# Two-layer graph network block in raw Bass: completion semaphores for the constant fills, and the waits on them

A Trainium2 kernel in raw Bass, reviewed for correctness before it was run.

## The reference

~~~python
import numpy as np
import jax
import jax.numpy as jnp
def _softmax(x, axis=-1):
    return jax.nn.softmax(x, axis=axis)
def _gelu(x):
    return jax.nn.gelu(x, approximate=True)
def _silu(x):
    return jax.nn.silu(x)
def _sigmoid(x):
    return jax.nn.sigmoid(x)
def _layernorm(x, axis=-1, eps=1e-05):
    m = jnp.mean(x, axis=axis, keepdims=True)
    v = jnp.var(x, axis=axis, keepdims=True)
    return (x - m) / jnp.sqrt(v + eps)
def _scatter_add(tgt, idx, src, axis=0):
    return tgt.at[idx].add(src)
def _segment_sum(src, seg, n):
    return jax.ops.segment_sum(src, seg, n)
kernel_name = 'mk_adj_preln_d2_adj_r2_f254b9'
def setup_inputs(seed: int=0):
    np.random.seed(seed)
    _w = jnp.asarray
    def _rec_inputs():
        import jax
        import jax.numpy as jnp
        _gk = jax.random.key(seed)
        x = -0.0005207 + 1.001 * jax.random.normal(jax.random.fold_in(_gk, 1), (2048, 256), jnp.float32)
        _a = jax.random.bernoulli(jax.random.fold_in(_gk, 2), 0.00195312, (2048, 2048))
        _a = jnp.logical_or(_a, jnp.eye(2048, dtype=bool))
        _af = _a.astype(jnp.float32)
        _af = _af * jax.random.uniform(jax.random.fold_in(_gk, 3), (2048, 2048), jnp.float32, 0.05, 1)
        adj = _af
        return (x, adj)
    x, adj = _rec_inputs()
    def _L0_gnn_setup():
        import jax, jax.numpy as jnp
        import numpy as np
        N, D_IN, D_ATTN, STEPS, P_NUC, TAU = (2048, 256, 64, 2, 0.9, 1.0)
        LN_EPS = 1e-05
        def _xavier(key, shape):
            fan_in, fan_out = (shape[-2], shape[-1])
            lim = np.sqrt(6.0 / (fan_in + fan_out))
            return jax.random.uniform(key, shape, jnp.float32, -lim, lim)
        def _adj_from_feats(Xa, W1, W2, W3):
            Q = Xa @ W1
            K = Xa @ W3
            logits = Q @ W2 @ K.T / TAU
            idx = jnp.argsort(-logits, axis=1)
            vals = jnp.take_along_axis(logits, idx, axis=1)
            csum = jnp.cumsum(jax.nn.softmax(vals, axis=1), axis=1)
            k_i = jnp.sum(csum < P_NUC, axis=1) + 1
            ranks = jnp.arange(logits.shape[1])[None, :]
            keep_sorted = ranks < k_i[:, None]
            inv = jnp.argsort(idx, axis=1)
            keep = jnp.take_along_axis(keep_sorted, inv, axis=1)
            masked = jnp.where(keep, logits, -jnp.inf)
            return jax.nn.softmax(masked, axis=1)
        key = jax.random.key(seed)
        ks = jax.random.split(key, 9)
        return {'X': jax.random.normal(ks[0], (N, D_IN), jnp.float32), 'S': jax.random.uniform(ks[1], (N, N), jnp.float32), 'W1': _xavier(ks[2], (D_IN, D_ATTN)), 'W2': _xavier(ks[3], (D_ATTN, D_ATTN)), 'W3': _xavier(ks[4], (D_IN, D_ATTN)), 'U1': _xavier(ks[5], (STEPS, D_IN, D_IN)), 'U2': _xavier(ks[6], (STEPS, D_IN, D_IN)), 'U3': _xavier(ks[7], (STEPS, D_IN, D_IN)), 'gamma': jnp.ones((D_IN,), jnp.float32), 'beta': jnp.zeros((D_IN,), jnp.float32)}
    _L0_gnn_all = _L0_gnn_setup()
    _L0_gnn_in = {k: v for k, v in _L0_gnn_all.items() if k in ('W1', 'W2', 'W3', 'U1', 'U2', 'U3', 'gamma', 'beta')}
    del _L0_gnn_all
    def _L1_gnn_setup():
        import jax, jax.numpy as jnp
        import numpy as np
        N = 3072
        D_IN = 256
        D_OUT = 256
        DENSITY = 0.005
        key = jax.random.key(seed)
        ks = jax.random.split(key, 12)
        x = jax.random.normal(ks[0], (N, D_IN), dtype=jnp.float32)
        adj_a = (jax.random.uniform(ks[1], (N, N)) < DENSITY).astype(jnp.float32)
        adj_b = (jax.random.uniform(ks[2], (N, N)) < DENSITY).astype(jnp.float32)
        W_sa = jax.random.normal(ks[3], (D_IN, D_OUT), dtype=jnp.float32) * (1.414 / np.sqrt(D_IN + D_OUT))
        a_sa = jax.random.normal(ks[4], (1, 2 * D_OUT), dtype=jnp.float32) * (1.414 / np.sqrt(1 + 2 * D_OUT))
        stdv = 1.0 / np.sqrt(D_OUT)
        W_gcnb = jax.random.uniform(ks[5], (D_IN, D_OUT), minval=-stdv, maxval=stdv, dtype=jnp.float32)
        b_gcnb = jax.random.uniform(ks[6], (D_OUT,), minval=-stdv, maxval=stdv, dtype=jnp.float32)
        s = 1.0 / np.sqrt(2 * D_IN)
        Wa = jax.random.uniform(ks[7], (1, 2 * D_IN), minval=-s, maxval=s, dtype=jnp.float32)
        ba = jax.random.uniform(ks[8], (1,), minval=-s, maxval=s, dtype=jnp.float32)
        Wb = jax.random.uniform(ks[9], (1, 2 * D_IN), minval=-s, maxval=s, dtype=jnp.float32)
        bb = jax.random.uniform(ks[10], (1,), minval=-s, maxval=s, dtype=jnp.float32)
        return {'x': x, 'adj_a': adj_a, 'adj_b': adj_b, 'W_sa': W_sa, 'a_sa': a_sa, 'W_gcnb': W_gcnb, 'b_gcnb': b_gcnb, 'Wa': Wa, 'ba': ba, 'Wb': Wb, 'bb': bb}
    _L1_gnn_all = _L1_gnn_setup()
    _L1_gnn_in = {k: v for k, v in _L1_gnn_all.items() if k in ('W_sa', 'a_sa', 'W_gcnb', 'b_gcnb', 'Wa', 'ba', 'Wb', 'bb')}
    del _L1_gnn_all
    return {'x': x, 'adj': adj, 'L0_gnn_W1': _L0_gnn_in['W1'], 'L0_gnn_W2': _L0_gnn_in['W2'], 'L0_gnn_W3': _L0_gnn_in['W3'], 'L0_gnn_U1': _L0_gnn_in['U1'], 'L0_gnn_U2': _L0_gnn_in['U2'], 'L0_gnn_U3': _L0_gnn_in['U3'], 'L0_gnn_gamma': _L0_gnn_in['gamma'], 'L0_gnn_beta': _L0_gnn_in['beta'], 'L1_gnn_W_sa': _L1_gnn_in['W_sa'], 'L1_gnn_a_sa': _L1_gnn_in['a_sa'], 'L1_gnn_W_gcnb': _L1_gnn_in['W_gcnb'], 'L1_gnn_b_gcnb': _L1_gnn_in['b_gcnb'], 'L1_gnn_Wa': _L1_gnn_in['Wa'], 'L1_gnn_ba': _L1_gnn_in['ba'], 'L1_gnn_Wb': _L1_gnn_in['Wb'], 'L1_gnn_bb': _L1_gnn_in['bb']}
def reference(x, adj, L0_gnn_W1, L0_gnn_W2, L0_gnn_W3, L0_gnn_U1, L0_gnn_U2, L0_gnn_U3, L0_gnn_gamma, L0_gnn_beta, L1_gnn_W_sa, L1_gnn_a_sa, L1_gnn_W_gcnb, L1_gnn_b_gcnb, L1_gnn_Wa, L1_gnn_ba, L1_gnn_Wb, L1_gnn_bb):
    import jax
    import jax.numpy as jnp
    def _L0_gnn_ref(X, S, W1, W2, W3, U1, U2, U3, gamma, beta):
        import jax, jax.numpy as jnp
        import numpy as np
        N, D_IN, D_ATTN, STEPS, P_NUC, TAU = (2048, 256, 64, 2, 0.9, 1.0)
        LN_EPS = 1e-05
        def _xavier(key, shape):
            fan_in, fan_out = (shape[-2], shape[-1])
            lim = np.sqrt(6.0 / (fan_in + fan_out))
            return jax.random.uniform(key, shape, jnp.float32, -lim, lim)
        def _adj_from_feats(Xa, W1, W2, W3):
            Q = Xa @ W1
            K = Xa @ W3
            logits = Q @ W2 @ K.T / TAU
            idx = jnp.argsort(-logits, axis=1)
            vals = jnp.take_along_axis(logits, idx, axis=1)
            csum = jnp.cumsum(jax.nn.softmax(vals, axis=1), axis=1)
            k_i = jnp.sum(csum < P_NUC, axis=1) + 1
            ranks = jnp.arange(logits.shape[1])[None, :]
            keep_sorted = ranks < k_i[:, None]
            inv = jnp.argsort(idx, axis=1)
            keep = jnp.take_along_axis(keep_sorted, inv, axis=1)
            masked = jnp.where(keep, logits, -jnp.inf)
            return jax.nn.softmax(masked, axis=1)
        n = X.shape[0]
        S = S + jnp.eye(n, dtype=X.dtype)
        Rf = S / jnp.clip(S.sum(axis=1, keepdims=True), 1e-12)
        Rb = S / jnp.clip(S.sum(axis=0), 1e-12)[:, None]
        Xf, Xb, Xa = (X, X, X)
        Z = jnp.zeros_like(X)
        for s in range(STEPS):
            A = _adj_from_feats(Xa, W1, W2, W3)
            Xf = Rf @ Xf
            Xb = Rb @ Xb
            Xa = A @ Xa
            Z = Z + (Xf @ U1[s] + Xb @ U2[s] + Xa @ U3[s])
        Y = X + Z
        mu = Y.mean(axis=-1, keepdims=True)
        var = Y.var(axis=-1, keepdims=True)
        return (Y - mu) / jnp.sqrt(var + LN_EPS) * gamma + beta
    def _L1_gnn_ref(x, adj_a, adj_b, W_sa, a_sa, W_gcnb, b_gcnb, Wa, ba, Wb, bb):
        import jax, jax.numpy as jnp
        import numpy as np
        N = 3072
        D_IN = 256
        D_OUT = 256
        DENSITY = 0.005
        type_sum_a = adj_a @ x
        type_sum_b = adj_b @ x
        attn_a = jax.nn.sigmoid(jnp.concatenate([type_sum_a, x], axis=1) @ Wa.T + ba)
        attn_b = jax.nn.sigmoid(jnp.concatenate([type_sum_b, x], axis=1) @ Wb.T + bb)
        h = x @ W_sa
        Hd = h.shape[1]
        s_left = h @ a_sa[0, :Hd]
        s_right = h @ a_sa[0, Hd:]
        scores = s_left[:, None] + s_right[None, :]
        e = jnp.where(adj_a != 0, jnp.exp(-jax.nn.leaky_relu(scores, 0.01)), 0.0)
        attn = e / (jnp.sum(e, axis=1, keepdims=True) + 1e-05)
        x_a = attn @ h
        x_b = adj_b @ (x @ W_gcnb) + b_gcnb
        return jax.nn.sigmoid(attn_a * x_a + attn_b * x_b)
    h = jnp.maximum(_layernorm(x, axis=-1), 0.0)
    x = x + _L0_gnn_ref(h, adj, L0_gnn_W1, L0_gnn_W2, L0_gnn_W3, L0_gnn_U1, L0_gnn_U2, L0_gnn_U3, L0_gnn_gamma, L0_gnn_beta)
    h = jnp.maximum(_layernorm(x, axis=-1), 0.0)
    x = x + _L1_gnn_ref(h, adj, adj, L1_gnn_W_sa, L1_gnn_a_sa, L1_gnn_W_gcnb, L1_gnn_b_gcnb, L1_gnn_Wa, L1_gnn_ba, L1_gnn_Wb, L1_gnn_bb)
    return x
_drawn_inputs = setup_inputs
def setup_inputs(seed=0):
    import zlib
    import numpy as np
    out = dict(_drawn_inputs(seed))
    spreads = {'L0_gnn_gamma': (1.0, 0.2), 'L0_gnn_beta': (0.0, 0.1)}
    factors = {'L1_gnn_a_sa': 8.0, 'L1_gnn_b_gcnb': 8.0, 'L1_gnn_Wa': 8.0, 'L1_gnn_Wb': 3.602}
    for name, (base, spread) in spreads.items():
        noise = np.random.default_rng([zlib.crc32(name.encode()), seed]).standard_normal(out[name].shape)
        drawn = base * np.exp(spread * noise) if base else spread * noise
        out[name] = jnp.asarray(drawn.astype(out[name].dtype))
    for name, factor in factors.items():
        out[name] = (out[name] * factor).astype(out[name].dtype)
    return out
~~~

## The kernel before

This version failed with a semaphore race:

~~~text
SemaphoreRace: Pool (I-161) waits for semaphore $112 constants_set >= 2, which can be met by Pool (I-157) (incremented it to 1), Pool (I-158) (incremented it to 2) and also by Pool (I-157) (incremented it to 1), DVE (I-608) (incremented it to 3): on hardware the wait may pass after either.
~~~

~~~python
import math
import numpy as np
import concourse.bass as bass
from concourse import mybir
from contextlib import ExitStack
def gnn_block_program(nc, x_d, adjt_d, w1t_d, w2_d, w3_d, u1_d, u2_d, u3_d, gamma_d, beta_d,
                      wsa_d, asa_d, wg_d, bg_d, wgate_d, ba_d, bb_d, ident_d, out_d):
    F32 = mybir.dt.float32
    F16 = mybir.dt.float16
    ALU = mybir.AluOpType
    ACT = mybir.ActivationFunctionType
    AX = mybir.AxisListType
    P = 128
    N, D = x_d.shape
    NT = N // P
    KD = D // P
    DA = w2_d.shape[0]
    NP = NT // 2
    CH = 512
    NCH = N // CH
    LN_EPS = 1e-5
    P_NUC = 0.9
    SQK = 64.0
    LSCALE = 1.0 / (SQK * SQK)
    FLOOR = (1.0 - P_NUC) / N
    WIDTH = -math.log(FLOOR)
    PASSES = 22
    ctx = ExitStack()
    with ctx:
        def sb(name, shape, dt=F32):
            return ctx.enter_context(nc.sbuf_tensor(name, shape, dt))
        def ps(name, shape):
            return ctx.enter_context(nc.psum_tensor(name, shape, F32))
        def sem(name):
            return ctx.enter_context(nc.semaphore(name))
        ident = sb("ident", [P, P])
        ones = sb("ones", [P, P])
        w1t = sb("w1t", [DA, D])
        w22 = sb("w22", [DA, 2 * DA])
        w33 = sb("w33", [P, KD, 2 * DA])
        w12 = sb("w12", [P, KD, 2 * DA])
        u12a = sb("u12a", [P, KD, 2 * D])
        u12b = sb("u12b", [P, KD, 2 * D])
        u3 = sb("u3", [P, KD, 2 * D])
        gamma = sb("gamma", [P, D])
        beta = sb("beta", [P, D])
        wsg = sb("wsg", [P, KD, D + 4])
        wg = sb("wg", [P, KD, D])
        asa = sb("asa", [P, 2 * D])
        bg = sb("bg", [P, D])
        bab = sb("bab", [P, 2])
        xc = sb("xc", [P, NT, D + 2])
        xt = sb("xt", [P, KD, N])
        qs = sb("qs", [P, N], F16)
        kh = sb("kh", [P, N], F16)
        kl = sb("kl", [P, N], F16)
        ew = sb("ew", [P, 2, N])
        em = sb("em", [P, N])
        emt = sb("emt", [P, NT, P])
        adjb = sb("adjb", [P, 2, N])
        cacc = sb("cacc", [P, NT, P // 2])
        pst = sb("pst", [P, D + 1])
        pair_t = sb("pair_t", [P, 2, KD, P])
        ptt = pair_t[:, 0, :, :]
        xst = sb("xst", [P, D])
        xtt = pair_t[:, 1, :, :]
        z = sb("z", [P, NT, D])
        pu2 = sb("pu2", [P, NT, D])
        g = sb("g", [P, NT, 2 * D])
        r3 = sb("r3", [P, NT, D])
        stats = sb("stats", [P, NT, 6])
        mv = sb("mv", [P, NT, 2])
        rstd = sb("rstd", [P, NT])
        nmr = sb("nmr", [P, NT])
        tn = sb("tn", [P, NT])
        half = sb("half", [P, NT])
        rinv = sb("rinv", [P, NT])
        cinv = sb("cinv", [P, NT])
        nmax = sb("nmax", [P, 2])
        nbias = sb("nbias", [P, 2])
        zsum = sb("zsum", [P, 2])
        target = sb("target", [P, 1])
        lo = sb("lo", [P, 1])
        probe = sb("probe", [P, 1])
        hit = sb("hit", [P, 1])
        mass = sb("mass", [P, 1])
        den = sb("den", [P, 1])
        dinv = sb("dinv", [P, 2])
        junk = em[:, 0:N // 2].bitcast(F16)
        w = pair_t[:, :, :, :].rearrange("p a k n -> p (a k n)")
        sl = sb("sl", [P, NT])
        sr = sb("sr", [P, NT])
        ga = sb("ga", [P, NT, 2])
        gz = sb("gz", [P, 2])
        ge = sb("ge", [P, 2])
        fe = u12a[:, 0, :].rearrange("p (a n) -> p a n", a=2)
        fin = u12a[:, 1, :].rearrange("p (a n) -> p a n", a=2)
        pL = ps("pL", [P, N])
        pT = [ps("pT0", [P, CH]), ps("pT1", [P, CH])]
        pS = ps("pS", [P, CH])
        pA = ps("pA", [P, CH])
        s_wts = sem("weights_loaded")
        s_x = sem("x_loaded")
        s_x2 = sem("x_loaded_again")
        s_adj = [sem("adj_loaded0"), sem("adj_loaded1")]
        s_adjf = [sem("adj_used0"), sem("adj_used1")]
        s_csum = [sem("adj_summed0"), sem("adj_summed1")]
        s_out = sem("out_stored")
        s_dve = sem("dve_chain")
        s_pool = sem("pool_chain")
        s_ms = sem("constants_set")
        s_var = sem("variance_ready")
        s_pow = sem("rsqrt_guess_ready")
        s_nrm = sem("norm_ready")
        s_xc = sem("x_normed")
        s_w12p = sem("w12_product")
        s_w12 = sem("w12_ready")
        s_tp = [sem("transposed0"), sem("transposed1")]
        s_te = [sem("transpose_copied0"), sem("transpose_copied1")]
        s_xtc = sem("xt_ready")
        s_qp = [sem("qk_product0"), sem("qk_product1")]
        s_qe = [sem("qk_split0"), sem("qk_split1")]
        s_qh = [sem("qk_high0"), sem("qk_high1")]
        s_L = sem("logits_ready")
        s_max = sem("max_ready")
        s_e = sem("exp_ready")
        s_em = sem("kept_ready")
        s_emu = sem("kept_transposed")
        s_et = sem("kept_columns_copied")
        s_A = sem("attention_product")
        s_Ae = sem("attention_copied")
        s_S = sem("adjacency_product")
        s_Se = sem("adjacency_copied")
        s_pt = sem("p_transposed")
        s_ptc = sem("p_columns_copied")
        s_PU = sem("p_u_products")
        s_PUe = sem("p_u_products_read")
        s_at = sem("ax_transposed")
        s_atc = sem("ax_columns_copied")
        s_AU = sem("ax_u3_product")
        s_AUe = sem("ax_u3_product_read")
        s_h1 = sem("h1_ready")
        s_m = sem("h_products")
        s_me = sem("h_products_read")
        s_gs = sem("g_scaled")
        s_diag = sem("diag_ready")
        s_slb = sem("s_left_spread")
        s_slc = sem("s_left_copied")
        s_sco = sem("scores_ready")
        s_lr = sem("leaky_ready")
        s_ex = sem("edge_exp_ready")
        s_mk = sem("edge_weights_ready")
        s_mku = sem("edge_weights_used")
        s_xa = sem("xa_product")
        s_xb = sem("xb_product")
        s_rd = sem("products_read")
        s_gz = sem("gate_logits")
        s_ge = sem("gate_exp")
        s_y = sem("y_ready")
        s_ye = sem("y_exp")
        s_fin = sem("out_tile_ready")
        edge = em
        sco = ew[:, 0, :]
        lrb = ew[:, 1, :]
        slb = g[:, :, :].rearrange("p t n -> p (t n)")[:, NT * 2 * D - N:]
        h257 = g[:, :, :].rearrange("p t n -> p (t n)")[:, 0:NT * (D + 1)].rearrange("p (t n) -> p t n", t=NT)
        xgate = xc
        WTS = 16 * 21
        block = ctx.enter_context(nc.Block())
        @block.sync
        def _(sp):
            sp.dma_start(r3[:, :, :], x_d.rearrange("(t p) n -> p t n", p=P)).then_inc(s_x, 16)
            loads = [(ident[:, :], ident_d), (w1t[:, :], w1t_d),
                     (w22[:, 0:DA], w2_d), (w22[:, DA:2 * DA], w2_d),
                     (w33[:, :, 0:DA], w3_d.rearrange("(k p) n -> p k n", p=P)),
                     (w33[:, :, DA:2 * DA], w3_d.rearrange("(k p) n -> p k n", p=P)),
                     (gamma[:, :], gamma_d.partition_broadcast(P)), (beta[:, :], beta_d.partition_broadcast(P)),
                     (wsg[:, :, 0:D], wsa_d.rearrange("(k p) n -> p k n", p=P)),
                     (wsg[:, :, D:D + 4], wgate_d.rearrange("(k p) n -> p k n", p=P)),
                     (wg[:, :, :], wg_d.rearrange("(k p) n -> p k n", p=P)),
                     (asa[:, :], asa_d.partition_broadcast(P)), (bg[:, :], bg_d.partition_broadcast(P)),
                     (bab[:, 0:1], ba_d.partition_broadcast(P)), (bab[:, 1:2], bb_d.partition_broadcast(P))]
            for s in range(2):
                for dst, c, u_d in ((u12a if s == 0 else u12b, 0, u1_d), (u12a if s == 0 else u12b, 1, u2_d), (u3, s, u3_d)):
                    loads.append((dst[:, :, c * D:(c + 1) * D], u_d[s, :, :].rearrange("(k p) n -> p k n", p=P)))
            for dst, src in loads:
                sp.dma_start(dst, src).then_inc(s_wts, 16)
            assert 16 * len(loads) == WTS
            def adj_pair(sweep, q):
                for b in range(2):
                    if sweep > 0:
                        sp.wait_ge(s_adjf[b], NP * sweep + q)
                    else:
                        sp.wait_ge(s_adjf[b], q)
                    if sweep == 0:
                        sp.wait_ge(s_csum[b], q)
                    elif sweep == 1 and isinstance(q, int):
                        sp.wait_ge(s_csum[b], NP)
                    sp.dma_start(adjb[:, b, :], adjt_d[bass.ds(2 * q + b, 1), :, :].rearrange("a p n -> p (a n)")
                                 ).then_inc(s_adj[b], 16)
            with sp.Fori(0, NP) as q:
                adj_pair(0, q)
            adj_pair(1, 0)
            with sp.Fori(1, NP) as q:
                adj_pair(1, q)
            with sp.Fori(0, NP) as q:
                adj_pair(2, q)
        @block.gpsimd
        def _(pool):
            pool.memset(ones[:, :], 1.0).then_inc(s_ms, 1)
            pool.memset(half[:, :], -0.5).then_inc(s_ms, 1)
            pool.memset(cacc[:, :, :], 0.0).then_inc(s_pool, 1)
            pool.wait_ge(s_ms, 2)
            def rsqrt_guess(n):
                pool.wait_ge(s_var, n + 1)
                pool.tensor_tensor(rstd[:, :], tn[:, :], half[:, :], ALU.pow).then_inc(s_pow, 1)
            rsqrt_guess(0)
            with pool.Fori(0, NP) as q:
                for b in range(2):
                    pool.wait_ge(s_adj[b], 16 * q + 16)
                    blk = adjb[:, b, :].rearrange("p (t h i) -> p t h i", h=2, i=P // 2)
                    pool.wait_ge(s_pool, 4 * q + 2 * b + 1)
                    pool.tensor_tensor(cacc[:, :, :], cacc[:, :, :], blk[:, :, 0, :], ALU.add).then_inc(s_pool, 1)
                    pool.wait_ge(s_pool, 4 * q + 2 * b + 2)
                    pool.tensor_tensor(cacc[:, :, :], cacc[:, :, :], blk[:, :, 1, :], ALU.add).then_inc(s_pool, 1)
                    pool.wait_ge(s_pool, 4 * q + 2 * b + 3)
                    pool.nop().then_inc(s_csum[b], 1)
            rsqrt_guess(1)
            pool.wait_ge(s_A, NT)
            pool.wait_ge(s_PUe, NT)
            pool.dma_start(xc[:, :, 0:D], x_d.rearrange("(t p) n -> p t n", p=P)).then_inc(s_x2, 16)
            rsqrt_guess(2)
            pool.wait_ge(s_slc, 1)
            pool.wait_ge(s_me, NT)
            with pool.Fori(0, NT) as t:
                pool.wait_ge(s_lr, t)
                pool.tensor_tensor(sco.rearrange("p (t i) -> p t i", i=P),
                                   slb[:, bass.ds(t * P, P)].rearrange("p (a i) -> p a i", a=1).to_broadcast([P, NT, P]),
                                   sr[:, :].rearrange("p (t a) -> p t a", a=1).to_broadcast([P, NT, P]),
                                   ALU.add).then_inc(s_sco, 1)
        @block.scalar
        def _(act):
            def rows(t):
                return bass.ds(t * P, P)
            act.wait_ge(s_x, 16)
            act.wait_ge(s_nrm, 1)
            for t in range(NT):
                act.activation(xc[:, t, 0:D], r3[:, t, :], ACT.Relu, bias=nmr[:, t:t + 1],
                               scale=rstd[:, t:t + 1]).then_inc(s_xc, 1)
            for k in range(KD):
                act.wait_ge(s_w12p, k + 1)
                act.activation(w12[:, k, :], pS[:, k * P:(k + 1) * P], ACT.Copy).then_inc(s_w12, 1)
            def xt_copies(s):
                for n in range(KD * NCH):
                    b = n % 2
                    act.wait_ge(s_tp[b], 4 * s + n // 2 + 1)
                    act.activation(xt[:, n % KD, (n // KD) * CH:(n // KD + 1) * CH], pT[b][:, :], ACT.Copy).then_inc(s_te[b], 1)
            def qk_high(s):
                for n in range(NCH):
                    for b, dst in ((0, qs), (1, kh)):
                        act.wait_ge(s_qp[b], NCH * s + n + 1)
                        act.activation(dst[:, n * CH:(n + 1) * CH], pT[b][:, :], ACT.Copy, scale=SQK).then_inc(s_qh[b], 1)
            def exps(s, t, b):
                act.wait_ge(s_max, s * NT + t + 1)
                if s > 0 or not isinstance(t, int) or t >= 2:
                    act.wait_ge(s_em, s * NT + t - 1)
                act.activation(ew[:, b, :], pL[:, :], ACT.Exp, bias=nbias[:, b:b + 1], scale=LSCALE,
                               accum_out=zsum[:, b:b + 1]).then_inc(s_e, 1)
            def tile(s, t, b, more):
                if more:
                    exps(s, t + 1, 1 - b)
                if s == 0:
                    act.wait_ge(s_pt, t + 1)
                    act.activation(ptt[:, :, :], pS[:, 0:KD * P], ACT.Copy).then_inc(s_ptc, 1)
                for q in range(NCH):
                    act.wait_ge(s_emu, NCH * (s * NT + t) + q + 1)
                    if q == 0:
                        act.wait_ge(s_A, s * NT + t)
                    act.activation(emt[:, 4 * q:4 * q + 4, :], pT[q % 2][:, :], ACT.Copy).then_inc(s_et, 1)
                if s == 0:
                    act.wait_ge(s_A, t + 1)
                    act.activation(xst[:, :], pA[:, 0:D], ACT.Copy, scale=dinv[:, b:b + 1]).then_inc(s_Ae, 1)
                    act.wait_ge(s_at, t + 1)
                    act.activation(xtt[:, :, :], pA[:, 0:KD * P], ACT.Copy).then_inc(s_atc, 1)
                    act.activation(xt[:, :, rows(t)], pA[:, 0:KD * P].rearrange("p (k i) -> p k i", k=KD), ACT.Copy).then_inc(s_atc, 1)
            for s in range(2):
                if s == 0:
                    xt_copies(s)
                qk_high(s)
                exps(s, 0, 0)
                if s == 0:
                    tile(s, 0, 0, True)
                    tile(s, 1, 1, True)
                    with act.Fori(1, NP - 1) as q:
                        for b in range(2):
                            tile(s, 2 * q + b, b, True)
                else:
                    with act.Fori(0, NP - 1) as q:
                        for b in range(2):
                            tile(s, 2 * q + b, b, True)
                tile(s, NT - 2, 0, True)
                tile(s, NT - 1, 1, False)
            act.wait_ge(s_nrm, 2)
            for t in range(NT):
                act.activation(r3[:, t, :], pu2[:, t, :], ACT.Relu, bias=nmr[:, t:t + 1],
                               scale=rstd[:, t:t + 1]).then_inc(s_h1, 1)
            xt_copies(1)
            act.wait_ge(s_slb, NT)
            act.activation(slb[:, :], pL[:, :], ACT.Copy).then_inc(s_slc, 1)
            with act.Fori(0, NT) as t:
                act.wait_ge(s_lr, t + 1)
                act.activation(lrb, lrb, ACT.Exp, scale=-1.0).then_inc(s_ex, 1)
                act.wait_ge(s_gz, t + 1)
                act.activation(ge[:, :], gz[:, :], ACT.Exp, scale=-1.0).then_inc(s_ge, 1)
                act.wait_ge(s_y, t + 1)
                act.activation(fe[:, 0, :], fe[:, 1, :], ACT.Exp, scale=-1.0).then_inc(s_ye, 1)
                act.wait_ge(s_fin, t + 1)
                act.dma_start(out_d[bass.ds(t * P, P), :], fin[:, 0, :]).then_inc(s_out, 16)
                act.wait_ge(s_out, 16 * t + 16)
            act.wait_ge(s_out, 16 * NT)
        @block.vector
        def _(dve):
            link_base = [0]
            link_n = [0]
            def link(ins):
                link_n[0] += 1
                ins.then_inc(s_dve, 1)
                dve.wait_ge(s_dve, link_base[0] + link_n[0])
            def loop(lo_, hi_, body, links):
                start = link_base[0] + link_n[0]
                with dve.Fori(lo_, hi_) as q:
                    link_base[0] = start + (q - lo_) * links
                    link_n[0] = 0
                    body(q)
                    assert link_n[0] == links, (link_n[0], links)
                link_base[0] = start + (hi_ - lo_) * links
                link_n[0] = 0
            def norm(n, src):
                for t in range(NT):
                    ins = dve.bn_stats(stats[:, t, :], src[:, t, 0:D])
                link(ins)
                for t in range(NT):
                    ins = dve.bn_aggr(mv[:, t, :], stats[:, t, :])
                link(ins)
                dve.tensor_scalar(tn[:, :], mv[:, :, 1], LN_EPS, None, ALU.add).then_inc(s_var, 1)
                dve.wait_ge(s_pow, n + 1)
                link(dve.tensor_tensor(nmr[:, :], rstd[:, :], rstd[:, :], ALU.mult))
                link(dve.tensor_tensor(nmr[:, :], nmr[:, :], tn[:, :], ALU.mult))
                link(dve.tensor_scalar(nmr[:, :], nmr[:, :], -0.5, 1.5, ALU.mult, ALU.add))
                link(dve.tensor_tensor(rstd[:, :], rstd[:, :], nmr[:, :], ALU.mult))
                link(dve.scalar_tensor_tensor(nmr[:, :], mv[:, :, 0], -1.0, rstd[:, :], ALU.mult, ALU.mult))
            dve.memset(xc[:, :, D:D + 1], 1.0).then_inc(s_ms, 1)
            dve.wait_ge(s_x, 16)
            norm(0, r3)
            dve.nop().then_inc(s_nrm, 1)
            def qk_low(s):
                for n in range(NCH):
                    cols = slice(n * CH, (n + 1) * CH)
                    dve.wait_ge(s_qh[0], NCH * s + n + 1)
                    dve.scalar_tensor_tensor(qs[DA:P, cols], pT[0][DA:P, :], SQK, qs[DA:P, cols],
                                             ALU.mult, ALU.subtract).then_inc(s_qe[0], 1)
                    dve.wait_ge(s_qh[1], NCH * s + n + 1)
                    dve.scalar_tensor_tensor(kl[:, cols], pT[1][:, :], SQK, kh[:, cols],
                                             ALU.mult, ALU.subtract).then_inc(s_qe[1], 1)
            def row_max(s, t, b):
                dve.wait_ge(s_L, s * NT + t + 1)
                link(dve.tensor_reduce(nmax[:, b:b + 1], pL[:, :], AX.X, ALU.max))
                dve.tensor_scalar(nbias[:, b:b + 1], nmax[:, b:b + 1], -LSCALE, None, ALU.mult).then_inc(s_max, 1)
            def threshold(s, t, b):
                dve.wait_ge(s_e, s * NT + t + 1)
                dve.wait_ge(s_emu, NCH * (s * NT + t))
                dve.tensor_scalar(target[:, :], zsum[:, b:b + 1], P_NUC, None, ALU.mult)
                dve.tensor_scalar(probe[:, :], zsum[:, b:b + 1], FLOOR * math.exp(WIDTH / 2), None, ALU.mult)
                link(dve.tensor_scalar(lo[:, :], zsum[:, b:b + 1], FLOOR, None, ALU.mult))
                for n in range(PASSES):
                    link(dve.scalar_tensor_tensor(junk[:, :], ew[:, b, :], probe[:, :], ew[:, b, :],
                                                  ALU.is_ge, ALU.mult, accum_out=mass[:, :]))
                    link(dve.scalar_tensor_tensor(hit[:, :], mass[:, :], target[:, :], probe[:, :], ALU.is_ge, ALU.mult))
                    dve.tensor_scalar(probe[:, :], hit[:, :], lo[:, :], math.exp(WIDTH / 2 ** (n + 2)), ALU.max, ALU.mult)
                    link(dve.tensor_tensor(lo[:, :], hit[:, :], lo[:, :], ALU.max))
            def tile(s, t, b, more):
                if more:
                    row_max(s, t + 1, 1 - b)
                if s == 0:
                    dve.wait_ge(s_S, t + 1)
                    dve.wait_ge(s_pt, t)
                    dve.tensor_tensor(pst[:, :], pS[:, 0:D + 1], xc[:, bass.ds(t, 1), 0:D + 1].rearrange("p a n -> p (a n)"),
                                      ALU.add).then_inc(s_Se, 1)
                    dve.wait_ge(s_Se, t + 1)
                    link(dve.tensor_scalar(den[:, :], pst[:, D:D + 1], 1e-12, None, ALU.max))
                    link(dve.reciprocal(rinv[:, bass.ds(t, 1)], den[:, :]))
                else:
                    dve.wait_ge(s_S, NT + t + 1)
                    gt = g[:, bass.ds(t, 1), :].rearrange("p a n -> p (a n)")
                    zt = z[:, bass.ds(t, 1), :].rearrange("p a n -> p (a n)")
                    pt = pu2[:, bass.ds(t, 1), :].rearrange("p a n -> p (a n)")
                    ins = dve.tensor_tensor(w[:, :], pS[:, :], gt, ALU.add)
                    ins.then_inc(s_Se, 1)
                    dve.wait_ge(s_Se, NT + t + 1)
                    link(dve.scalar_tensor_tensor(zt, w[:, 0:D], rinv[:, bass.ds(t, 1)], zt, ALU.mult, ALU.add))
                    link(dve.tensor_tensor(w[:, 0:D], w[:, D:2 * D], pt, ALU.add))
                    link(dve.scalar_tensor_tensor(zt, w[:, 0:D], cinv[:, bass.ds(t, 1)], zt, ALU.mult, ALU.add))
                threshold(s, t, b)
                dve.scalar_tensor_tensor(em[:, :], ew[:, b, :], lo[:, :], ew[:, b, :], ALU.is_ge, ALU.mult,
                                         accum_out=den[:, :]).then_inc(s_em, 1)
                dve.wait_ge(s_em, s * NT + t + 1)
                link(dve.reciprocal(dinv[:, b:b + 1], den[:, :]))
                if s == 0:
                    dve.wait_ge(s_PU, t + 1)
                    xrow = xc[:, bass.ds(t, 1), 0:D].rearrange("p a n -> p (a n)")
                    zt = z[:, bass.ds(t, 1), :].rearrange("p a n -> p (a n)")
                    rt = rinv[:, bass.ds(t, 1)]
                    dve.scalar_tensor_tensor(zt, pT[0][:, 0:D], rt, xrow, ALU.mult, ALU.add)
                    dve.tensor_copy(pu2[:, bass.ds(t, 1), :].rearrange("p a n -> p (a n)"), pT[0][:, D:2 * D])
                    dve.tensor_scalar(g[:, bass.ds(t, 1), 0:D].rearrange("p a n -> p (a n)"), pT[1][:, 0:D], rt, None, ALU.mult)
                    dve.tensor_copy(g[:, bass.ds(t, 1), D:2 * D].rearrange("p a n -> p (a n)"), pT[1][:, D:2 * D]).then_inc(s_PUe, 1)
                    dve.wait_ge(s_PUe, t + 1)
                    dve.wait_ge(s_AU, t + 1)
                    dve.tensor_tensor(zt, pT[0][:, 0:D], zt, ALU.add)
                    dve.tensor_copy(r3[:, bass.ds(t, 1), :].rearrange("p a n -> p (a n)"), pT[0][:, D:2 * D]).then_inc(s_AUe, 1)
                    dve.wait_ge(s_AUe, t + 1)
                else:
                    dve.wait_ge(s_A, NT + t + 1)
                    zt = z[:, bass.ds(t, 1), :].rearrange("p a n -> p (a n)")
                    dve.scalar_tensor_tensor(zt, pA[:, 0:D], dinv[:, b:b + 1], zt, ALU.mult, ALU.add).then_inc(s_Ae, 1)
                    dve.wait_ge(s_Ae, NT + t + 1)
            per_tile = {0: 1 + 2 + 1 + 3 * PASSES + 1, 1: 1 + 3 + 1 + 3 * PASSES + 1}
            for s in range(2):
                qk_low(s)
                row_max(s, 0, 0)
                def pair(q):
                    for b in range(2):
                        tile(s, 2 * q + b, b, True)
                loop(0, NP - 1, pair, 2 * per_tile[s])
                tile(s, NT - 2, 0, True)
                tile(s, NT - 1, 1, False)
                if s == 0:
                    dve.wait_ge(s_pool, 2 * NT + 1)
                    link(dve.tensor_reduce(cinv[:, :], cacc[:, :, :], AX.X, ALU.add))
                    link(dve.tensor_scalar(cinv[:, :], cinv[:, :], 1.0, 1e-12, ALU.add, ALU.max))
                    link(dve.reciprocal(cinv[:, :], cinv[:, :]))
                    dve.tensor_tensor(g[:, :, D:2 * D], g[:, :, D:2 * D],
                                      cinv[:, :].rearrange("p (t a) -> p t a", a=1).to_broadcast([P, NT, D]),
                                      ALU.mult).then_inc(s_gs, 1)
            norm(1, z)
            dve.wait_ge(s_x2, 16)
            for t in range(NT):
                ins = dve.tensor_scalar(z[:, t, :], z[:, t, :], rstd[:, t:t + 1], nmr[:, t:t + 1], ALU.mult, ALU.add)
            link(ins)
            link(dve.tensor_tensor(z[:, :, :], z[:, :, :], gamma[:, :].rearrange("p (a n) -> p a n", a=1).to_broadcast([P, NT, D]), ALU.mult))
            link(dve.tensor_tensor(z[:, :, :], z[:, :, :], beta[:, :].rearrange("p (a n) -> p a n", a=1).to_broadcast([P, NT, D]), ALU.add))
            link(dve.tensor_tensor(pu2[:, :, :], z[:, :, :], xc[:, :, 0:D], ALU.add))
            norm(2, pu2)
            dve.nop().then_inc(s_nrm, 1)
            dve.memset(h257[:, :, D:D + 1], 1.0).then_inc(s_ms, 1)
            for t in range(NT):
                dve.wait_ge(s_m, t + 1)
                dve.tensor_copy(h257[:, t, 0:D], pT[0][:, 0:D])
                dve.tensor_copy(xgate[:, t, D:D + 2], pT[0][:, D:D + 2])
                dve.tensor_copy(ga[:, t, :], pT[0][:, D + 2:D + 4])
                link(dve.tensor_copy(xgate[:, t, 0:D], pT[1][:, 0:D]))
                dve.scalar_tensor_tensor(w[:, 0:D], h257[:, t, 0:D], 1.0, asa[:, 0:D], ALU.mult, ALU.mult,
                                         accum_out=sl[:, t:t + 1])
                link(dve.scalar_tensor_tensor(w[:, D:2 * D], h257[:, t, 0:D], 1.0, asa[:, D:2 * D], ALU.mult, ALU.mult,
                                              accum_out=sr[:, t:t + 1]))
                dve.nop().then_inc(s_me, 1)
            for t in range(NT):
                if t >= 2:
                    dve.wait_ge(s_slb, t - 1)
                dve.tensor_scalar(emt[:, t % 2, :], ident[:, :], sl[:, t:t + 1], None, ALU.mult).then_inc(s_diag, 1)
            def l1_tile(t, q, b):
                dve.wait_ge(s_sco, t + 1)
                dve.wait_ge(s_mk, t)
                dve.scalar_tensor_tensor(lrb, sco, 0.01, sco, ALU.mult, ALU.max).then_inc(s_lr, 1)
                dve.wait_ge(s_ex, t + 1)
                dve.wait_ge(s_adj[b], 16 * (2 * NP + q) + 16)
                dve.wait_ge(s_xa, t)
                dve.scalar_tensor_tensor(edge[:, :], adjb[:, b, :], 0.0, lrb, ALU.not_equal, ALU.mult).then_inc(s_mk, 1)
                dve.wait_ge(s_xb, t + 1)
                dve.wait_ge(s_ge, t)
                gat = ga[:, bass.ds(t, 1), :].rearrange("p a n -> p (a n)")
                link(dve.tensor_tensor(gz[:, :], pS[:, D:D + 2], gat, ALU.add))
                dve.tensor_tensor(gz[:, :], gz[:, :], bab[:, :], ALU.add).then_inc(s_gz, 1)
                link(dve.tensor_tensor(fe[:, 1, :], pS[:, 0:D], bg[:, :], ALU.add))
                dve.wait_ge(s_ge, t + 1)
                link(dve.tensor_scalar(ge[:, :], ge[:, :], 1.0, None, ALU.add))
                link(dve.reciprocal(ge[:, :], ge[:, :]))
                dve.wait_ge(s_xa, t + 1)
                link(dve.tensor_scalar(den[:, :], pA[:, D:D + 1], 1e-5, None, ALU.add))
                link(dve.reciprocal(den[:, :], den[:, :]))
                link(dve.tensor_tensor(den[:, :], den[:, :], ge[:, 0:1], ALU.mult))
                link(dve.tensor_scalar(fe[:, 1, :], fe[:, 1, :], ge[:, 1:2], None, ALU.mult))
                dve.scalar_tensor_tensor(fe[:, 1, :], pA[:, 0:D], den[:, :], fe[:, 1, :], ALU.mult, ALU.add).then_inc(s_y, 1)
                dve.wait_ge(s_y, t + 1)
                dve.nop().then_inc(s_rd, 1)
                dve.wait_ge(s_ye, t + 1)
                link(dve.tensor_scalar(fe[:, 0, :], fe[:, 0, :], 1.0, None, ALU.add))
                link(dve.reciprocal(fe[:, 0, :], fe[:, 0, :]))
                dve.wait_ge(s_out, 16 * t)
                dve.tensor_tensor(fin[:, 0, :], fe[:, 0, :], pu2[:, bass.ds(t, 1), :].rearrange("p a n -> p (a n)"), ALU.add).then_inc(s_fin, 1)
            def l1_pair(q):
                for b in range(2):
                    l1_tile(2 * q + b, q, b)
            loop(0, NP, l1_pair, 2 * 10)
        @block.tensor
        def _(pe):
            def mm(out, lhs, rhs, k, n):
                return pe.matmul(out, lhs, rhs, start=(k == 0), stop=(k == n - 1))
            pe.wait_ge(s_wts, WTS)
            for k in range(KD):
                mm(pS[:, k * P:(k + 1) * P], w1t[:, k * P:(k + 1) * P], w22[:, :], 0, 1).then_inc(s_w12p, 1)
            def x_transposes(s, src, ready):
                for n in range(KD * NCH):
                    k, c, b = n % KD, n // KD, n % 2
                    pe.wait_ge(ready, 4 * c + 4)
                    if n >= 2 or s > 0:
                        pe.wait_ge(s_te[b], 4 * s + n // 2)
                    for m in range(4):
                        ins = pe.transpose(pT[b][:, m * P:(m + 1) * P], src[:, 4 * c + m, k * P:(k + 1) * P], ident[:, :])
                    ins.then_inc(s_tp[b], 1)
            def qk(s):
                for n in range(NCH):
                    for b, wt in ((0, w12), (1, w33)):
                        if n > 0 or s > 0:
                            pe.wait_ge(s_qe[b], NCH * s + n)
                        if n == 0 and s == 0:
                            pe.wait_ge(s_te[b], 4)
                        if n == 0 and s > 0:
                            pe.wait_ge(s_AUe, NT)
                        for k in range(KD):
                            ins = mm(pT[b][:, :], wt[:, k, :], xt[:, k, n * CH:(n + 1) * CH], k, KD)
                        ins.then_inc(s_qp[b], 1)
            def logits(s, t):
                if s > 0 or not isinstance(t, int) or t > 0:
                    pe.wait_ge(s_e, s * NT + t)
                for n in range(NCH):
                    cols = slice(n * CH, (n + 1) * CH)
                    mm(pL[:, cols], qs[:, bass.ds(t * P, P)], kh[:, cols], 0, 2)
                    ins = mm(pL[:, cols], qs[:, bass.ds(t * P, P)], kl[:, cols], 1, 2)
                ins.then_inc(s_L, 1)
            def tile(s, t, q, b, more):
                if more:
                    logits(s, t + 1)
                pe.wait_ge(s_adj[b], 16 * (s * NP + q) + 16)
                rhs = xc if s == 0 else g
                width = D + 1 if s == 0 else 2 * D
                if s == 0:
                    pe.wait_ge(s_ptc, t)
                else:
                    pe.wait_ge(s_Se, NT + t)
                for j in range(NT):
                    ins = mm(pS[:, 0:width], adjb[:, b, j * P:(j + 1) * P], rhs[:, j, 0:width], j, NT)
                ins.then_inc(s_S, 1)
                pe.wait_ge(s_S, s * NT + t + 1)
                pe.nop().then_inc(s_adjf[b], 1)
                if s == 0:
                    pe.wait_ge(s_Se, t + 1)
                    for k in range(KD):
                        ins = pe.transpose(pS[:, k * P:(k + 1) * P], pst[:, k * P:(k + 1) * P], ident[:, :])
                    ins.then_inc(s_pt, 1)
                pe.wait_ge(s_em, s * NT + t + 1)
                if s == 0:
                    pe.wait_ge(s_AUe, t)
                for c in range(NCH):
                    if c >= 2:
                        pe.wait_ge(s_et, NCH * (s * NT + t) + c - 1)
                    elif s > 0:
                        pe.wait_ge(s_et, NCH * (s * NT + t))
                    for m in range(4):
                        col = (4 * c + m) * P
                        ins = pe.transpose(pT[c % 2][:, m * P:(m + 1) * P], em[:, col:col + P], ident[:, :])
                    ins.then_inc(s_emu, 1)
                if s == 1:
                    pe.wait_ge(s_Ae, NT + t)
                    rhs = r3
                for j in range(NT):
                    if j % 4 == 0:
                        pe.wait_ge(s_et, NCH * (s * NT + t) + j // 4 + 1)
                    ins = mm(pA[:, 0:D], emt[:, j, :], (xc if s == 0 else r3)[:, j, 0:D], j, NT)
                ins.then_inc(s_A, 1)
                if s == 0:
                    pe.wait_ge(s_ptc, t + 1)
                    for k in range(KD):
                        mm(pT[0][:, :], ptt[:, k, :], u12a[:, k, :], k, KD)
                    for k in range(KD):
                        ins = mm(pT[1][:, :], ptt[:, k, :], u12b[:, k, :], k, KD)
                    ins.then_inc(s_PU, 1)
                    pe.wait_ge(s_Ae, t + 1)
                    for k in range(KD):
                        ins = pe.transpose(pA[:, k * P:(k + 1) * P], xst[:, k * P:(k + 1) * P], ident[:, :])
                    ins.then_inc(s_at, 1)
                    pe.wait_ge(s_PUe, t + 1)
                    pe.wait_ge(s_atc, 2 * t + 1)
                    for k in range(KD):
                        ins = mm(pT[0][:, :], xtt[:, k, :], u3[:, k, :], k, KD)
                    ins.then_inc(s_AU, 1)
                    pe.wait_ge(s_atc, 2 * t + 2)
            for s in range(2):
                if s == 0:
                    pe.wait_ge(s_ms, 3)
                    x_transposes(0, xc, s_xc)
                    for b in range(2):
                        pe.wait_ge(s_te[b], 4)
                    pe.wait_ge(s_w12, KD)
                qk(s)
                for b in range(2):
                    pe.wait_ge(s_qe[b], NCH * (s + 1))
                if s == 1:
                    pe.wait_ge(s_gs, 1)
                logits(s, 0)
                with pe.Fori(0, NP - 1) as q:
                    for b in range(2):
                        tile(s, 2 * q + b, q, b, True)
                tile(s, NT - 2, NP - 1, 0, True)
                tile(s, NT - 1, NP - 1, 1, False)
            x_transposes(1, r3, s_h1)
            for b in range(2):
                pe.wait_ge(s_te[b], 8)
            for t in range(NT):
                if t >= 1:
                    pe.wait_ge(s_me, t)
                for k in range(KD):
                    mm(pT[0][:, 0:D + 4], xt[:, k, t * P:(t + 1) * P], wsg[:, k, :], k, KD)
                for k in range(KD):
                    ins = mm(pT[1][:, 0:D], xt[:, k, t * P:(t + 1) * P], wg[:, k, :], k, KD)
                ins.then_inc(s_m, 1)
            pe.wait_ge(s_me, NT)
            pe.wait_ge(s_ms, 4)
            for t in range(NT):
                pe.wait_ge(s_diag, t + 1)
                mm(pL[:, t * P:(t + 1) * P], ones[:, :], emt[:, t % 2, :], 0, 1).then_inc(s_slb, 1)
            with pe.Fori(0, NP) as q:
                for b in range(2):
                    t = 2 * q + b
                    pe.wait_ge(s_adj[b], 16 * (2 * NP + q) + 16)
                    pe.wait_ge(s_rd, t)
                    for j in range(NT):
                        ins = mm(pS[:, 0:D + 2], adjb[:, b, j * P:(j + 1) * P], xgate[:, j, :], j, NT)
                    ins.then_inc(s_xb, 1)
                    pe.wait_ge(s_mk, t + 1)
                    for j in range(NT):
                        ins = mm(pA[:, 0:D + 1], edge[:, j * P:(j + 1) * P], h257[:, j, :], j, NT)
                    ins.then_inc(s_xa, 1)
                    pe.wait_ge(s_xb, t + 1)
                    pe.nop().then_inc(s_adjf[b], 1)
    return nc
_IDENT = np.eye(128, dtype=np.float32)
def kernel(x, adj, L0_gnn_W1, L0_gnn_W2, L0_gnn_W3, L0_gnn_U1, L0_gnn_U2, L0_gnn_U3, L0_gnn_gamma, L0_gnn_beta,
           L1_gnn_W_sa, L1_gnn_a_sa, L1_gnn_W_gcnb, L1_gnn_b_gcnb, L1_gnn_Wa, L1_gnn_ba, L1_gnn_Wb, L1_gnn_bb):
    import concourse.bacc as bacc
    from concourse.bass_utils import run_bass_kernel_spmd
    x = np.asarray(x)
    adj = np.asarray(adj)
    n, d = x.shape
    nt = n // 128
    wa, wb = np.asarray(L1_gnn_Wa), np.asarray(L1_gnn_Wb)
    arrays = {
        "x": x,
        "adjt": np.asarray(adj).reshape(nt, 128, nt, 128).transpose(0, 3, 2, 1).reshape(nt, 128, n),
        "w1t": np.asarray(L0_gnn_W1).T,
        "w2": L0_gnn_W2, "w3": L0_gnn_W3, "u1": L0_gnn_U1, "u2": L0_gnn_U2, "u3": L0_gnn_U3,
        "gamma": L0_gnn_gamma, "beta": L0_gnn_beta,
        "wsa": L1_gnn_W_sa, "asa": np.asarray(L1_gnn_a_sa).reshape(2 * d), "wg": L1_gnn_W_gcnb, "bg": L1_gnn_b_gcnb,
        "wgate": np.stack([wa[0, :d], wb[0, :d], wa[0, d:], wb[0, d:]], axis=1),
        "ba": L1_gnn_ba, "bb": L1_gnn_bb, "ident": _IDENT,
    }
    arrays = {k: np.ascontiguousarray(np.asarray(v)) for k, v in arrays.items()}
    nc = bacc.Bacc("TRN2", target_bir_lowering=False, num_devices=1)
    args = [nc.dram_tensor(f"in_{k}", v.shape, mybir.dt.from_np(v.dtype), kind="ExternalInput").ap() for k, v in arrays.items()]
    out = nc.dram_tensor("out_x", (n, d), mybir.dt.float32, kind="ExternalOutput").ap()
    gnn_block_program(nc, *args, out)
    r = run_bass_kernel_spmd(nc, [{f"in_{k}": v for k, v in arrays.items()}], core_ids=[0])
    return r.results[0]["out_x"]
~~~

## The change

The kernel computes a two-step attention and adjacency layer and then an edge-attention layer over 2048 nodes. It uses hand-placed semaphores and streams the transposed adjacency three times. This change gives the two ones-columns that the Vector engine fills, in `xc` and `h257`, their own semaphore `s_col`. `s_ms` then counts only the Pool fills of `ones` and `half`, so each wait on a constant is met by one engine's increments. The tensor engine waits for `s_col` before its first use of each column and for `s_ms` before it multiplies by `ones`.

~~~diff
--- before.py
+++ after.py
@@ -108,8 +108,9 @@
         s_out = sem("out_stored")
         s_dve = sem("dve_chain")
         s_pool = sem("pool_chain")
         s_ms = sem("constants_set")
+        s_col = sem("column_of_ones")
         s_var = sem("variance_ready")
         s_pow = sem("rsqrt_guess_ready")
         s_nrm = sem("norm_ready")
         s_xc = sem("x_normed")
@@ -348,9 +349,9 @@
                 link(dve.tensor_tensor(nmr[:, :], nmr[:, :], tn[:, :], ALU.mult))
                 link(dve.tensor_scalar(nmr[:, :], nmr[:, :], -0.5, 1.5, ALU.mult, ALU.add))
                 link(dve.tensor_tensor(rstd[:, :], rstd[:, :], nmr[:, :], ALU.mult))
                 link(dve.scalar_tensor_tensor(nmr[:, :], mv[:, :, 0], -1.0, rstd[:, :], ALU.mult, ALU.mult))
-            dve.memset(xc[:, :, D:D + 1], 1.0).then_inc(s_ms, 1)
+            dve.memset(xc[:, :, D:D + 1], 1.0).then_inc(s_col, 1)
             dve.wait_ge(s_x, 16)
             norm(0, r3)
             dve.nop().then_inc(s_nrm, 1)
             def qk_low(s):
@@ -451,9 +452,9 @@
             link(dve.tensor_tensor(z[:, :, :], z[:, :, :], beta[:, :].rearrange("p (a n) -> p a n", a=1).to_broadcast([P, NT, D]), ALU.add))
             link(dve.tensor_tensor(pu2[:, :, :], z[:, :, :], xc[:, :, 0:D], ALU.add))
             norm(2, pu2)
             dve.nop().then_inc(s_nrm, 1)
-            dve.memset(h257[:, :, D:D + 1], 1.0).then_inc(s_ms, 1)
+            dve.memset(h257[:, :, D:D + 1], 1.0).then_inc(s_col, 1)
             for t in range(NT):
                 dve.wait_ge(s_m, t + 1)
                 dve.tensor_copy(h257[:, t, 0:D], pT[0][:, 0:D])
                 dve.tensor_copy(xgate[:, t, D:D + 2], pT[0][:, D:D + 2])
@@ -596,9 +597,9 @@
                     ins.then_inc(s_AU, 1)
                     pe.wait_ge(s_atc, 2 * t + 2)
             for s in range(2):
                 if s == 0:
-                    pe.wait_ge(s_ms, 3)
+                    pe.wait_ge(s_col, 1)
                     x_transposes(0, xc, s_xc)
                     for b in range(2):
                         pe.wait_ge(s_te[b], 4)
                     pe.wait_ge(s_w12, KD)
@@ -624,9 +625,10 @@
                 for k in range(KD):
                     ins = mm(pT[1][:, 0:D], xt[:, k, t * P:(t + 1) * P], wg[:, k, :], k, KD)
                 ins.then_inc(s_m, 1)
             pe.wait_ge(s_me, NT)
-            pe.wait_ge(s_ms, 4)
+            pe.wait_ge(s_col, 2)
+            pe.wait_ge(s_ms, 2)
             for t in range(NT):
                 pe.wait_ge(s_diag, t + 1)
                 mm(pL[:, t * P:(t + 1) * P], ones[:, :], emt[:, t % 2, :], 0, 1).then_inc(s_slb, 1)
             with pe.Fori(0, NP) as q:
~~~

## The check

The check is the build for the chip, then a run in the instruction-level simulator with its race detector on. The run must end, and the outputs must be finite and agree with the reference within bounds. The ways it can end:

A. it passes
B. a data race: two accesses to the same memory (SBUF, PSUM or DRAM) that nothing orders, a PSUM bank conflict among them
C. a semaphore race: a wait that different increments can meet, or an increment or clear that is not ordered with a wait and can change what the wait sees
D. deadlock or hang: instructions wait on each other for ever, whether the build finds the cycle, the simulator stops, or the run times out
E. NaN or inf turns up in an output or on the way
F. wrong values: finite, but they differ from the reference by more than the check allows
G. a read of memory that was never written or still holds another tile's data, or an access out of bounds
H. the build refuses the kernel: no space, an operand or instruction that the hardware rules do not allow, or a check of the builder such as low-precision accumulation
I. the chip stops the program with an error

## The review, before the run

**The changed semaphores.** `s_ms` now receives two increments, both from Pool. `pool.wait_ge(s_ms, 2)` and `pe.wait_ge(s_ms, 2)` need both. `s_col` receives two from DVE. The second comes after `norm(2, pu2)`, long after PE passed `pe.wait_ge(s_col, 1)`, and DVE got there through PE results. The reported race is closed.

**Other semaphores with two writers.** `s_Ae` is raised by ACT in step 0 and by DVE in step 1. PE has waited for all 16 ACT increments before any step-1 product that DVE waits on, so this is safe. `s_adj[b]` has one DMA in flight, held by `s_adjf[b]` and, in sweep 0, by `s_csum[b]`. `s_wts` is awaited only at its total, 21 × 16.

**Link counts.**
- Step 0 has 1+2+1+66+1 links per tile.
- Step 1 has 1+3+1+66+1.
- The last layer has 10.
- All three match the asserted values.
- `s_pool` ends at 1 + 32 = 33, which equals `2 * NT + 1`.

**`dinv`, least trust.** In step 0 ACT runs `act.activation(xst[:, :], pA[:, 0:D], ACT.Copy, scale=dinv[:, b:b + 1])` after `act.wait_ge(s_A, t + 1)`.
- DVE writes that column with `link(dve.reciprocal(dinv[:, b:b + 1], den[:, :]))`. It does so after the `em` instruction that raises `s_em`. The reciprocal raises only `s_dve`, which only DVE awaits.
- PE reaches `s_A` = t+1 through `s_em` ≥ t+1, `s_AUe` ≥ t and `s_et`. All of these are at or before the `em` instruction on the DVE side.
- ACT's own waits are `s_max` t+2 (raised at the start of the DVE tile), `s_em` t, `s_pt` and `s_emu`. None comes after the reciprocal.
- The first DVE increment after the reciprocal that PE awaits is `s_PUe` t+1. PE awaits it after `s_Ae` t+1, which is too late for ACT.

At t=0 the read of `dinv[:, 0:1]` therefore has no order against its writer. In practice 16 transposes and 16 matmuls lie between, so the value would usually be right. A detector that follows ordering rather than time still sees an unordered write and read of the same bytes. Step 1 is safe because DVE reads its own linked value.

**`pS` at the start.** PE issues two matmuls into columns 0:128 and 128:256 of one bank, each raising `s_w12p`. ACT reads the first half after `act.wait_ge(s_w12p, k + 1)` with k=0. Nothing orders that read against the second matmul's write. The bytes differ but the bank is the same. The Trainium skill's PSUM page says two engines on one bank and quadrant collide even at different columns. This is a second unordered pair, earlier in the program.

**PSUM elsewhere, safe.**
- `pL` goes PE → DVE → ACT → PE through `s_L`, `s_max`, `s_e`.
- `pT` is held by `s_te`, `s_qe`, `s_et`, `s_PUe`, `s_AUe` and `s_me`.
- `pA` is held by `s_Ae` and `s_atc`, and in the last layer by `s_rd`.
- Four banks plus four single banks fill all eight.

**SBUF reuse, safe.**
- `junk` over `em` waits for `s_emu`.
- `emt` waits for `s_A`.
- `ew[b]` waits for `s_em` two tiles back.
- `pst` waits for `s_pt`.
- The reload of `xc` waits for `s_A` and `s_PUe` at NT.
- `h257` (0:4112) and `slb` (6144:8192) are disjoint in `g`.
- `fe` and `fin` reuse `u12a` after its last matmul.

**Space.** About 207 KiB per partition is used, and the earlier version already built. Only a semaphore was added.

**Deadlock.** Each step-0 tile, step-1 tile and last-layer trip was walked over the engines. No cycle was found.

**Numerics.** The fp16 high/low split of Q and K recovers nearly fp32 logits. The 22-pass bisection brackets the nucleus threshold between 0.1/N of the row sum and the whole sum. The algebra for `g`, `pu2`, `r3` and `cinv` matches the reference, and the exponentials stay finite.

Chances: A 7%, B 78%, C 5%, D 2%, E 1%, F 3%, G 1%, H 2%, I 1%.

Forecast: B

## The result

The version failed with a data race.

~~~text
PsumBankConflict: PSUM bank conflict (core 0): Activation READ(pS) and the earlier PE WRITE(pS) both use PSUM bank 6, partitions 0-31, and nothing orders them: the earlier instruction is PE instruction #2 and engine Activation is only synchronized with PE instructions through #1. Two engines may not access one 2048-byte PSUM bank within the same 32-partition quadrant at the same time, reads included and whether or not their bytes overlap (here partitions 0-127 on PE and 0-127 on Activation): the bank is one single-ported RAM per partition and the hardware does not arbitrate. On trn2 the NEFF runs to completion and NRT reports TRAINIUM_NC_ERROR_TYPE_PSUM_COLLISION (NRT_EXEC_COMPLETED_WITH_ERR, code 1004), a colliding read can return corrupted data and a colliding Activation or DVE write is mostly dropped; measured for every pairing of a PE write, an Activation read or write and a DVE read or write in one block, clean across quadrants and across banks. Order the two with a semaphore wait, or put them on different banks. (neuron-cc's scheduler fences such pairs, in a pass concourse does not run; Tile serializes the accesses to each PSUM bank.)
Prior Instruction I-3356 :  PE Matmult out=[dt.float32@pS_set+128:[[512, 128], [1, 128]]] in=[dt.float32@w22_set:[[128, 64], [1, 128]], dt.float32@w1t_set+128:[[256, 64], [1, 128]]] start_tensor_calc=True stop_tensor_calc=True tile_size=(64, 128) tile_position=(0, 0)  update:S[w12_product]++1
Current Instruction I-247 : ACT Activation wait:S[w12_product]>=1 out=[dt.float32@w12_set:[[256, 128], [1, 128]]] in=[dt.float32@pS_set:[[512, 128], [1, 128]], 0, 1, 0] func=ActivationFunctionType.Copy  update:S[w12_ready]++1
~~~

## The repair

A later version passed the same check. Against the failing version:

~~~diff
--- before.py
+++ after.py
@@ -144,6 +144,7 @@
         s_m = sem("h_products")
         s_me = sem("h_products_read")
         s_gs = sem("g_scaled")
+        s_dinv = sem("kept_mass_inverted")
         s_diag = sem("diag_ready")
         s_slb = sem("s_left_spread")
         s_slc = sem("s_left_copied")
@@ -248,9 +249,8 @@
             for t in range(NT):
                 act.activation(xc[:, t, 0:D], r3[:, t, :], ACT.Relu, bias=nmr[:, t:t + 1],
                                scale=rstd[:, t:t + 1]).then_inc(s_xc, 1)
-            for k in range(KD):
-                act.wait_ge(s_w12p, k + 1)
-                act.activation(w12[:, k, :], pS[:, k * P:(k + 1) * P], ACT.Copy).then_inc(s_w12, 1)
+            act.wait_ge(s_w12p, 1)
+            act.activation(w12[:, :, :], pS[:, 0:KD * P], ACT.Copy).then_inc(s_w12, 1)
             def xt_copies(s):
                 for n in range(KD * NCH):
                     b = n % 2
@@ -280,6 +280,7 @@
                     act.activation(emt[:, 4 * q:4 * q + 4, :], pT[q % 2][:, :], ACT.Copy).then_inc(s_et, 1)
                 if s == 0:
                     act.wait_ge(s_A, t + 1)
+                    act.wait_ge(s_dinv, t + 1)
                     act.activation(xst[:, :], pA[:, 0:D], ACT.Copy, scale=dinv[:, b:b + 1]).then_inc(s_Ae, 1)
                     act.wait_ge(s_at, t + 1)
                     act.activation(xtt[:, :, :], pA[:, 0:KD * P], ACT.Copy).then_inc(s_atc, 1)
@@ -405,7 +406,7 @@
                 dve.scalar_tensor_tensor(em[:, :], ew[:, b, :], lo[:, :], ew[:, b, :], ALU.is_ge, ALU.mult,
                                          accum_out=den[:, :]).then_inc(s_em, 1)
                 dve.wait_ge(s_em, s * NT + t + 1)
-                link(dve.reciprocal(dinv[:, b:b + 1], den[:, :]))
+                dve.reciprocal(dinv[:, b:b + 1], den[:, :]).then_inc(s_dinv, 1)
                 if s == 0:
                     dve.wait_ge(s_PU, t + 1)
                     xrow = xc[:, bass.ds(t, 1), 0:D].rearrange("p a n -> p (a n)")
@@ -422,10 +423,11 @@
                     dve.wait_ge(s_AUe, t + 1)
                 else:
                     dve.wait_ge(s_A, NT + t + 1)
+                    dve.wait_ge(s_dinv, NT + t + 1)
                     zt = z[:, bass.ds(t, 1), :].rearrange("p a n -> p (a n)")
                     dve.scalar_tensor_tensor(zt, pA[:, 0:D], dinv[:, b:b + 1], zt, ALU.mult, ALU.add).then_inc(s_Ae, 1)
                     dve.wait_ge(s_Ae, NT + t + 1)
-            per_tile = {0: 1 + 2 + 1 + 3 * PASSES + 1, 1: 1 + 3 + 1 + 3 * PASSES + 1}
+            per_tile = {0: 1 + 2 + 1 + 3 * PASSES, 1: 1 + 3 + 1 + 3 * PASSES}
             for s in range(2):
                 qk_low(s)
                 row_max(s, 0, 0)
@@ -509,7 +511,8 @@
                 return pe.matmul(out, lhs, rhs, start=(k == 0), stop=(k == n - 1))
             pe.wait_ge(s_wts, WTS)
             for k in range(KD):
-                mm(pS[:, k * P:(k + 1) * P], w1t[:, k * P:(k + 1) * P], w22[:, :], 0, 1).then_inc(s_w12p, 1)
+                ins = mm(pS[:, k * P:(k + 1) * P], w1t[:, k * P:(k + 1) * P], w22[:, :], 0, 1)
+            ins.then_inc(s_w12p, 1)
             def x_transposes(s, src, ready):
                 for n in range(KD * NCH):
                     k, c, b = n % KD, n // KD, n % 2
@@ -602,7 +605,7 @@
                     x_transposes(0, xc, s_xc)
                     for b in range(2):
                         pe.wait_ge(s_te[b], 4)
-                    pe.wait_ge(s_w12, KD)
+                    pe.wait_ge(s_w12, 1)
                 qk(s)
                 for b in range(2):
                     pe.wait_ge(s_qe[b], NCH * (s + 1))
~~~

## Which parts matter

Each of these was run through the same check:

- only the part of the repair at lines 428 to 428 (from `per_tile = {0: 1 + 2 + 1 + 3 * PASSES + 1, 1: 1 + 3 + 1 + 3 * PASSES +`) of the failing version: was refused by the build ("AssertionError: (142, 140) /   line 673, in kernel: gnn_block_program(nc, *args, out) /   line 322, in gnn_block_program: @block.vector")
- only the part of the repair at lines 512 to 605 (from `mm(pS[:, k * P:(k + 1) * P], w1t[:, k * P:(k + 1) * P], w22[:, :], 0, `) of the failing version: deadlocked ("DeadlockException: Deadlock detected! / simulate(): machine quiescent with 35 timeline(s) still parked — deadlock: /   core 0 I-249: parked on SemWait { wait: SyncWait { sync_type: semaphore, id: 118, ant_name: Some("w12_product"), wait_mode: sem_ge_imm, wait_value: Some(2), wait_reg: None }, receive_overhead_ns: 8 }")
- the repair without its part at lines 251 to 253 (from `for k in range(KD):`) of the failing version: deadlocked ("DeadlockException: Deadlock detected! / simulate(): machine quiescent with 35 timeline(s) still parked — deadlock: /   core 0 I-249: parked on SemWait { wait: SyncWait { sync_type: semaphore, id: 118, ant_name: Some("w12_product"), wait_mode: sem_ge_imm, wait_value: Some(2), wait_reg: None }, receive_overhead_ns: 8 }")
- the repair without its part at lines 283 to 408 (from `act.activation(xst[:, :], pA[:, 0:D], ACT.Copy, scale=dinv[:, b:b + 1]`) of the failing version: was refused by the build ("AssertionError: (142, 140) /   line 675, in kernel: gnn_block_program(nc, *args, out) /   line 322, in gnn_block_program: @block.vector")
- the repair without its part at lines 425 to 425 (from `zt = z[:, bass.ds(t, 1), :].rearrange("p a n -> p (a n)")`) of the failing version: failed with a data race ("RaceCondition: Single-core race (core 0) / READ(dinv) without proper synchronization with prior op WRITE(dinv) which is DVE instruction #1824, but this READ is only synchronized with DVE instructions through #1823. / Prior Instruction I-2160 : DVE Reciprocal wait:S[kept_ready]>=R[DVE_tmp_1823] out=[dt.float32@dinv_set:[[2, 128], [1, 1]]] in=[dt.float32@den_set:[[1, 128], [1, 1]]]  update:S[kept_mass_inverted]++1")
- the repair without its part at lines 428 to 428 (from `per_tile = {0: 1 + 2 + 1 + 3 * PASSES + 1, 1: 1 + 3 + 1 + 3 * PASSES +`) of the failing version: was refused by the build ("AssertionError: (140, 142) /   line 676, in kernel: gnn_block_program(nc, *args, out) /   line 323, in gnn_block_program: @block.vector")

## Why

**The fault.** At the start of its program, PE runs two matmuls into one PSUM tensor:

`mm(pS[:, k * P:(k + 1) * P], w1t[:, k * P:(k + 1) * P], w22[:, :], 0, 1).then_inc(s_w12p, 1)`

With KD = 2, matmul #1 writes columns 0:128 and raises `s_w12p` to 1. Matmul #2 writes columns 128:256 and raises it to 2. `pS` is 512 fp32 columns, which is one whole 2048-byte bank.

ACT's loop has `act.wait_ge(s_w12p, k + 1)` before each copy. At k=0 it waits for 1, which orders the copy after matmul #1 only. It then reads `pS[:, 0:128]`. Nothing orders that read against matmul #2.

The bytes differ, but the bank and all partitions are the same. That is the tool's message:
- The prior write is to `pS_set+128`.
- The read carries `wait:S[w12_product]>=1`.
- ACT is synchronized with PE "only … through #1" while the write is #2.

The edited lines do not touch this pair. It already stood in the previous version, which stopped at the `constants_set` race.

**The lines that cure it.** PE now raises `s_w12p` once, after the second matmul. ACT waits for 1 and copies both halves in one instruction. PE then waits for `s_w12` ≥ 1, because ACT raises it once. This is a real order, since ACT reads nothing of `pS` until both writes are complete.

The two sides must change together:
- With only PE's lines changed, or with the whole repair except ACT's, `s_w12p` stops at 1. ACT's k=0 wait passes, and its later k=1 wait for 2 (I-249) never does.
- ACT's `xt_copies` come after that wait in its code. By the code, PE's `x_transposes` can get no further than n=2, where it needs `s_te`.

A smaller cure for this bank would be `act.wait_ge(s_w12p, KD)` in ACT's loop with PE left as it was (not run).

**The other lines.** `s_dinv`, its waits, the changed reciprocal and `per_tile` have nothing to do with the reported conflict. They order ACT's `scale=dinv[:, b:b + 1]` after DVE's reciprocal, which previously raised only `s_dve`.

They also depend on one another:
- The reciprocal is no longer a `link`, so each tile has one link fewer. Step 0 goes from 71 to 70, so a pair goes from 142 to 140. Changing only the count, or only the link, trips the assertion as (142, 140) or (140, 142).
- DVE's own read of `dinv` in step 1 loses the order that `link` gave it. Without `dve.wait_ge(s_dinv, NT + t + 1)` the tool reports a race on `dinv`.

**What is not settled.** No run changes the `pS` lines on both sides and leaves the `dinv` lines as they were, so no run shows ACT's read of `dinv` being reported. The run without line 425 points that way. There DVE's waits on `s_em` and `s_A` together ordered its read only through the instruction before the reciprocal, and ACT's step-0 wait is on `s_A` too. By the code, ACT's other waits reach no later point, so a `dinv` race would probably have come next (not run).

## On a chip

Yes, if ACT's copy runs while the second matmul is writing. The Trainium skill's PSUM page says the hardware does not arbitrate a shared bank and quadrant: the run ends with status 1004 and a colliding read mostly returns wrong data, here part of `w12`. Whether the two overlap in time is not shown; it depends, among other things, on whether ACT is already waiting when the weights arrive.

## The review in hindsight

The forecast was right, and the review named the exact pair: "Nothing orders that read against the second matmul's write. The bytes differ but the bank is the same." The step that found that pair was setting the k=0 wait value of 1 against two matmuls in one bank.

The flaw is one of ranking. It gave `dinv` least trust and called `pS` "a second unordered pair", though it noted itself that `pS` comes "earlier in the program". The `pS` pair was the one reported.

The `dinv` argument is supported only indirectly: the repair orders that read, and the run without line 425 shows `s_A` not carrying the reciprocal to DVE. No run reports ACT's own read.

## What to carry to other kernels

When several matmuls fill parts of one PSUM bank and each raises a semaphore, a wait for the first count does not order a reader after the others, even if it reads only the finished columns. Check that the reader waits for the last of those writes into the bank, or that the parts lie in different banks, each read after its own write, and that the bank's next writer waits for the reader. When an increment is merged or moved, recount every wait and every asserted link count that relied on it: here half-changed versions deadlocked, were refused by the build, or raced.
